# A change to a kernel

A Trainium2 kernel in raw Bass. Each change is traced through the code before it is run; then its result is given, and at the end why.

## The inputs

From the reference program:

~~~python
kernel_name = 'mk_gnn_resnorm_d2_gnn_r32_786f76'
~~~

The reference program's inputs, by name, type and shape:

~~~text
x: float32 [3125, 160]
src: int32 [103125]
dst: int32 [103125]
edge_attr_10: float32 [103125, 10]
edge_attr_4: float32 [103125, 4]
edge_attr_64: float32 [103125, 64]
node_vec1: float32 [3125, 1]
node_vec1_n2: float32 [3125, 1]
node_vec1_n3: float32 [3125, 1]
L0_gnn_lin1_ws: float32 [64, 64]
L0_gnn_lin1_wv: float32 [32, 32]
L0_gnn_fc_w1: float32 [64, 64]
L0_gnn_fc_w2: float32 [64, 224]
L0_gnn_sc_ws: float32 [64, 96]
L0_gnn_sc_wv: float32 [32, 32]
L0_gnn_lin2_ws: float32 [96, 96]
L0_gnn_lin2_wv: float32 [128, 32]
L1_gnn_Ws_sc_a: float32 [64, 64]
L1_gnn_Wv_sc_a: float32 [32, 32]
L1_gnn_Ws_sc_c: float32 [64, 64]
L1_gnn_Wv_sc_c: float32 [32, 32]
L1_gnn_Ws_l1_a: float32 [64, 64]
L1_gnn_Wv_l1_a: float32 [32, 32]
L1_gnn_Ws_l1_c: float32 [64, 64]
L1_gnn_Wv_l1_c: float32 [32, 32]
L1_gnn_W_fc1: float32 [10, 100]
L1_gnn_W_fc2: float32 [100, 192]
L1_gnn_Ws_l2_a: float32 [96, 96]
L1_gnn_Wv_l2_a: float32 [96, 96]
L1_gnn_Ws_l2_c: float32 [96, 96]
L1_gnn_Wv_l2_c: float32 [96, 96]
L1_gnn_Ws_l3: float32 [96, 64]
L1_gnn_Wv_l3: float32 [96, 32]
~~~

## The kernel

This version passes the check below. Parts that the changes do not touch are left out, as marked.

~~~python
import math
from contextlib import ExitStack
import concourse.bass as bass
from concourse import mybir
from concourse.alu_op_type import AluOpType as ALU
F32 = mybir.dt.float32
I32 = mybir.dt.int32
ACT = mybir.ActivationFunctionType
AX = mybir.AxisListType
P = 128
TILE = 128
GROUP = 2 * TILE
Q = 4
ITER = Q * GROUP
# ... lines 15 to 17 left out
NB = 5
S, V = 64, 32
D = S + 3 * V
# ... lines 21 to 68 left out
def gnn_kernel(nc, ins, out, n_nodes, n_edges):
    n_iter = iterations(n_edges)
    n_groups = n_iter * Q
    n_pairs = n_groups // 2
    n_tiles = 2 * n_groups
    n_steps = node_steps(n_nodes)
    n_pad = n_steps * NB * P
    n_win = -(-n_nodes // SUB)
# ... lines 77 to 82 stand in the diff
    L1 = Layer(2, [(S, P, slice(1, 4), 0), (S + P, P, slice(0, 4, 3), 3), (0, S, slice(0, 1), 5)])
    U0, U1 = L0.units, L1.units
    with ExitStack() as ctx:
        def sb(name, shape, dt=F32):
            return ctx.enter_context(nc.sbuf_tensor(name, shape, dt))
        def sem(name):
            return ctx.enter_context(nc.semaphore(name))
# ... lines 90 to 92 left out
        first = sb("first", [1, n_pairs], I32)
# ... lines 94 to 111 left out
        prod = sb("prod", [P, Q, 2, L0.pn])
        rows = sb("rows", [P, Q, 2, D])
# ... lines 114 to 124 left out
        x1 = []
# ... lines 126 to 130 left out
        clear = len(clear_steps)
        x1 = [a for a, _ in x1]
        h_out = sb("h_out", [P, 2, NB, D])
# ... lines 134 to 139 left out
        tv = flat_prod[0:96, o:o + NB * 2 * P].rearrange("p (t m n) -> p t m n", t=NB, m=2)
        ts = flat_rows[:, 0:NB * P].rearrange("p (t n) -> p t n", t=NB)
# ... lines 142 to 149 left out
        base = []
# ... lines 151 to 156 left out
        result = [tile_of(t, L1)[:, 0:D] for t in range(n_rows)]
# ... lines 158 to 162 left out
        stat2 = sb("stat2", [P, n_rows, 2])
        std2 = sb("std2", [P, 3, n_rows])
        zero = sb("zero", [P, 1])
        eps = sb("eps", [P, 1])
        ps = ctx.enter_context(nc.psum_tensor("ps", [P, 8 * 512], F32))
        bank = [ps[:, 512 * b:512 * b + 512] for b in range(8)]
        hid_ps = ps[:, 0:2 * 512]
        AGG_BANK = (1, 3)
        pre_ps = bank[AGG_BANK[0]][:, WIN * U0:WIN * U0 + 192]
        h0_slots = [h_out[:, s] for s in range(2)]
        n0_ps = [ps[:, 512 * b:512 * b + NB * 256].rearrange("p (t c) -> p t c", t=NB)[:, :, 0:D] for b in (0, 3)]
# ... lines 174 to 180 stand in the diff
        dst_landed = sem("dst_landed")
        tables_landed = sem("tables_landed")
        attr_landed = sem("attr_landed")
        bound_ready = sem("bound_ready")
# ... lines 185 to 201 left out
        n0_in = [sem(f"n0_in{j}") for j in range(n_steps)]
# ... lines 203 to 207 left out
        n1_scaled = sem("n1_scaled")
# ... lines 209 to 211 left out
        n1_std = sem("n1_std")
        n1_x1 = sem("n1_x1")
        n1_turned = sem("n1_turned")
# ... lines 215 to 220 stand in the diff
        n1_chain = sem("n1_chain")
        n2_tile = sem("n2_tile")
        n2_read = sem("n2_read")
# ... lines 224 to 228 left out
        n2_out_dve = sem("n2_out_dve")
# ... lines 230 to 234 left out
        def wait(eng, s, value):
            if not isinstance(value, int) or value > 0:
                eng.wait_ge(s, value)
        def hold(eng, s, value):
            if not isinstance(value, int) or value > 0:
                eng.wait_ge(s, value)
# ... lines 241 to 250 stand in the diff
            if count > first:
                with eng.Fori(first, count) as i:
                    body(i)
        def run(eng, a, b, body):
            if b == a + 1:
                body(a)
            elif b > a:
                with eng.Fori(a, b) as i:
                    body(i)
        def with_nodes(eng, end, body):
            for i in range(2):
                body(i)
            a = 2
            for t, i in enumerate(node_at):
                run(eng, a, i, body)
                body(i, node=t)
                a = i + 1
            run(eng, a, end, body)
# ... lines 269 to 301 left out
        bound = setup[0:1, o:o + n_pairs]
        o += n_pairs
        late = setup[0:1, o:o + n_pairs]
# ... lines 305 to 333 left out
        class Link:
            def __init__(self, eng, s, start):
                self.eng, self.s, self.start, self.n = eng, s, start, 0
            def __call__(self, ins_):
                self.n += 1
                ins_.then_inc(self.s, 1)
                self.eng.wait_ge(self.s, self.start + self.n)
        class Edge:
            def __init__(self, n):
# ... lines 343 to 347 left out
                self.rows = [sem(f"e{n}_rows{q}") for q in range(Q)]
                self.hot = sem(f"e{n}_hot")
                self.whot = sem(f"e{n}_whot")
                self.prod = sem(f"e{n}_prod")
# ... lines 352 to 357 left out
                self.added = sem(f"e{n}_added")
                self.window = sem(f"e{n}_window")
        edge = [Edge(0), Edge(1)]
        edge_feats = [ins["edge64"], ins["edge10"]]
        def edge_loads(sp, l, part):
            e = edge[l]
            def nodes(i, par):
                sp.dma_start(idx[:, par], at(ins["src"], i)).then_inc(e.index[par], 16)
            def features(i):
                s = at(edge_feats[l], i)
                if l == 0:
                    sp.dma_start(edge_in[:, 0:512], s).then_inc(e.loaded, 16)
                else:
                    sp.dma_start(edge_in[0:10, 0:512], s[0]).then_inc(e.loaded, 16)
                    sp.dma_start(edge_in[32:42, 0:512], s[1]).then_inc(e.loaded, 16)
            def body(i, par):
                hold(sp, e.mixed, i)
                features(i)
                for q in range(Q):
                    hold(sp, e.rows[q], 32 * i)
                nodes(i + 1, par)
# ... lines 379 to 383 left out
            body(1, 0)
            with sp.Fori(2, n_iter - 2, 2) as i:
                body(i, 1)
                body(i + 1, 0)
            hold(sp, e.mixed, n_iter - 1)
            features(n_iter - 1)
        def edge_gathers(pool, l):
# ... lines 391 to 397 stand in the diff
                            out=rows[:, q, h], out_offset=None, in_=h_dram[l],
                            in_offset=bass.IndirectOffsetOnAxis(ap=idx[:, par, 2 * q + h:2 * q + h + 1], axis=0),
                        ).then_inc(e.rows[q], 16)
            looped2(pool, n_iter, body)
        def edge_silu(act, l, layer):
            e = edge[l]
            wide = P if l == 0 else GROUP
            scale = INV_SQRT(64) if l == 0 else 1.0
            def silu(i, q):
                wait(act, e.weights, (i - 1) * Q + q + 1)
                act.activation(hidden[:, q * wide:(q + 1) * wide], hid_ps[:, q * wide:(q + 1) * wide], ACT.Silu,
                               scale=scale).then_inc(e.hidden, 1)
            def evict(b, slot):
                act.wait_ge(e.zsum, b + 1)
                wait(act, e.agg, b - 1)
                act.activation(part[:, slot, 0:layer.pn], bank[4 + slot][:, 0:layer.pn], ACT.Copy).then_inc(e.part, 1)
            def body(i):
                act.wait_ge(e.mixed, i + 2)
                for q in range(2):
                    silu(i + 1, q)
                if not isinstance(i, int) or i > 0:
                    evict(2 * i - 1, 1)
                for q in range(2, Q):
                    silu(i + 1, q)
                evict(2 * i, 0)
            act.wait_ge(e.mixed, 1)
            for q in range(Q):
                silu(0, q)
            looped(act, n_iter - 1, body)
            evict(2 * n_iter - 3, 1)
            evict(2 * n_iter - 2, 0)
            evict(2 * n_iter - 1, 1)
        def weights_of(l, q):
            b = 2 + 4 * (q % 2)
# ... lines 432 to 437 stand in the diff
            agg = bank[AGG_BANK[l]][:, 0:WIN * layer.units].rearrange("p (n u) -> p n u", u=layer.units)
            def mix(i):
                pe.wait_ge(e.loaded, loads * i + loads)
                wait(pe, e.hidden, Q * i)
                if l == 0:
                    pe.matmul(bank[0], w1_0[:], edge_in[:, 0:512], start=True, stop=True).then_inc(e.mixed, 1)
                else:
                    pe.matmul(bank[0], w1_1[0:10], edge_in[0:10, 0:512], start=True, stop=True)
                    pe.matmul(bank[1], w1_1[32:42], edge_in[32:42, 0:512], start=True,
                              stop=True).then_inc(e.mixed, 1)
            def radial(i, q):
                pe.wait_ge(e.hidden, i * Q + q + 1)
                wait(pe, e.prod, i * Q + q - 1)
                w = weights_of(l, q)
                for h in range(2):
                    if l == 0:
                        r = slice(64 * h, 64 * h + 64)
                        mm = pe.matmul(w[:, h, 0:layer.wn], hidden[r, q * P:(q + 1) * P], w2_0[r], start=True,
                                       stop=True)
                    else:
                        c = (2 * q + h) * P
                        mm = pe.matmul(w[:, h, 0:layer.wn], hidden[:, c:c + P], w2_1[:], start=True, stop=True)
                mm.then_inc(e.weights, 1)
            def tile_sums(slot, summed):
                for t in range(4):
                    mm = pe.matmul(bank[4 + slot][SUB * 4 * t:SUB * 4 * (t + 1), 0:layer.pn],
                                   whot[:, slot, t].rearrange("p n a -> p (n a)"),
                                   prod[:, 2 * slot + t // 2, t % 2, 0:layer.pn], start=True, stop=True)
                mm.then_inc(summed, 1)
            def placed(slot):
                for m, (c, size, attrs, u) in enumerate(layer.chunks):
                    count = len(range(4)[attrs])
                    mm = pe.matmul(agg[0:size, :, u:u + count], part[:, slot, c:c + size], sel[:, slot, :, attrs],
                                   start=(m == 0), stop=(m == len(layer.chunks) - 1), skip_group_check=True)
# ... lines 472 to 478 stand in the diff
                pe.wait_ge(e.part, b + 1)
                pe.wait_ge(e.sel, b + 1)
# ... lines 481 to 487 stand in the diff
                pe.wait_ge(e.sel, b + 1)
                placed(slot)
                hold(pe, e.added, b * n_win + 1)
                with pe.Fori(1, n_win) as v:
                    pe.wait_ge(e.whot, b * n_win + v + 1)
                    tile_sums(slot, e.gsum)
                    pe.wait_ge(e.gpart, b * (n_win - 1) + v)
                    placed(slot)
            def body(i, last=False, node=None):
# ... lines 497 to 503 stand in the diff
                            wait(pe, n2_read, node)
                        node_sums(pe, l, node, pre_ps if l == 0 else bank[7][:, 0:2 * D])
                    if node is not None and slot == 1 and l == 0:
# ... lines 507 to 513 stand in the diff
                        if general:
                            every_window(b - 1, 1 - slot)
                        else:
                            block_sums(b - 1, 1 - slot)
            pe.wait_ge(banks_cleared, l + 1)
            mix(0)
            if general:
                looped(pe, n_iter - 1, body, first=2)
                body(n_iter - 1, last=True)
                every_window(n_pairs - 1, 1)
                pe.wait_ge(e.added, n_pairs * n_win)
                left = 0
            else:
                with_nodes(pe, n_iter - 1, body)
# ... lines 528 to 571 stand in the diff
                x = slice(t % NB * P, t % NB * P + P)
                pe.matmul(o[:, 0:96], xs[:, t // NB, x], self0[0:S, 0:96], start=True, stop=False)
                pe.matmul(o[:, 96:192], xv[:, t // NB, x], self0[0:96, 96:192], start=False, stop=False,
                          skip_group_check=True)
                for u in range(3):
                    pe.matmul(o[:, 96:192], unit(L0, t, u), r0[:, R0A + 96 * u:R0A + 96 * u + 96], start=False,
                              stop=False, skip_group_check=True)
                for u in range(3, 6):
                    b, n = R0B + 192 * (u - 3), 192 if u < 5 else 96
                    pe.matmul(o[:, 0:n], unit(L0, t, u), r0[:, b:b + n], start=False, stop=False,
                              skip_group_check=True)
                pe.matmul(o[:, 96:192], unit(L0, t, 6), r0[:, R0C:R0C + 96], start=False,
                          stop=True, skip_group_check=True)
                pe.matmul(o[:, 0:96], unit(L0, t, 7), r0[:, R0D:R0D + 96], start=False,
                          stop=True).then_inc(n1_tile, 1)
            else:
                pe.wait_ge(comp_placed, 16 * len(comp_parts))
                o = o.rearrange("p (m c) -> p m c", m=2)
                for m, u in enumerate((5, 0, 1, 4)):
                    pe.matmul(o[:, :, 0:S], unit(L1, t, u), r1[:, R1S + 128 * m:R1S + 128 * m + 128],
                              start=(m == 0), stop=(m == 3))
                pe.matmul(o[:, :, S:D], unit(L1, t, 3), r1[:, R1V:R1V + 192], start=True, stop=False)
                for k in range(3):
                    mm = pe.matmul(o[:, :, S + V * k:S + V * k + V], unit(L1, t, k), r1[:, R1W:R1W + 64],
                                   start=False, stop=(k == 2))
                mm.then_inc(n2_tile, 1)
        def node_rows(dve, l, t, o, link):
            if l == 0:
                dve.wait_ge(n1_tile, t + 1)
                dve.tensor_scalar(pre[t // NB][:, t % NB], o, row_scale(coef, t, 0), None,
                                  ALU.mult).then_inc(n1_scaled, 1)
                a, b = t * U0 * P + 288, min((t + 1) * U0 * P, n_pad * U1)
                if a < b:
                    dve.memset(acc[:, a:b], 0.0).then_inc(acc_freed, 1)
                return
            dve.wait_ge(n2_tile, t + 1)
            o = o.rearrange("p (m c) -> p m c", m=2)
            y, r = h_out[:, 0, 0], result[t]
            link(dve.tensor_tensor(base[t], base[t], x1[t // NB][:, t % NB], ALU.add))
            link(dve.scalar_tensor_tensor(out=y, in0=o[:, 0], scalar=row_scale(am, t, 0), in1=base[t], op0=ALU.mult,
                                          op1=ALU.add))
            dve.scalar_tensor_tensor(out=r[:, 0:S], in0=o[:, 1, 0:S], scalar=row_scale(am, t, 1), in1=y[:, 0:S],
                                     op0=ALU.mult, op1=ALU.add)
            dve.scalar_tensor_tensor(out=r[:, S:D].rearrange("p (c i) -> p i c", i=3),
                                     in0=o[:, 1, S:D].rearrange("p (i c) -> p i c", i=3),
                                     scalar=row_scale(am, t, 1),
                                     in1=y[:, S:D].rearrange("p (i c) -> p i c", i=3),
                                     op0=ALU.mult, op1=ALU.add).then_inc(n2_read, 1)
            dve.wait_ge(n2_read, t + 1)
            link(dve.bn_stats(moments[:, 0], r))
            dve.bn_aggr(stat2[:, t], moments[:, 0]).then_inc(n2_var, 1)
        def gated(dve, j, step):
            y = x1[j]
            dve.wait_ge(n1_gates, j + 1)
            dve.tensor_tensor(y[:, :, 0:S], pre[j][:, :, 0:S], gates[j][:, :, 0:S], ALU.mult)
            step(dve.tensor_tensor(
# ... lines 628 to 633 stand in the diff
            for t in range(NB):
                ins_ = dve.bn_stats(moments[:, t], y[:, t])
            step(ins_)
# ... lines 637 to 642 stand in the diff
                ins_ = dve.tensor_scalar(y[:, t], y[:, t], stat[:, t, 0:1], std[:, 1, t:t + 1], ALU.subtract,
                                         ALU.mult)
            step(ins_)
            ac = coef[:, j, 0:2].rearrange("p m t -> p t m")
            wait(dve, n1_turned, j)
            dve.tensor_tensor(zz_s, spread(y[:, :, 0:S], 2, 2), spread(ac, 3, S), ALU.mult)
            dve.tensor_tensor(zz_v, spread(y[:, :, S:D], 2, 2), spread(ac, 3, D - S), ALU.mult).then_inc(n1_x1, 1)
        def edge_vector(dve, l, layer, general):
            e = edge[l]
            U = layer.units
            def weighted_hot(w, slot, hot_slot, count, nodes):
# ... lines 654 to 656 left out
                dve.wait_ge(e.hot, count + 1)
                a = attr[:, 4 * w:4 * w + 4] if isinstance(w, int) else attr[:, bass.ds(w * 4, 4)]
                dve.tensor_tensor(whot[:, slot], spread(hot[:, hot_slot], 3, 4), spread(a, 2, SUB),
                                  ALU.mult).then_inc(e.whot, 1)
# ... lines 661 to 663 left out
            def products(i, q):
                dve.wait_ge(e.rows[q], 32 * i + 32)
                dve.wait_ge(e.weights, i * Q + q + 1)
                w = weights_of(l, q)
                dve.tensor_tensor(prod[:, q, :, 0:2 * S].rearrange("p h (k c) -> p h k c", k=2),
                                  w[:, :, 0:2 * S].rearrange("p h (k c) -> p h k c", k=2),
                                  spread(rows[:, q, :, 0:S], 2, 2), ALU.mult)
                for h in range(2):
                    ins_ = dve.tensor_tensor(
                        prod[:, q, h, 2 * S:layer.pn].rearrange("p (k i c) -> p k i c", k=layer.k, i=3),
                        spread(w[:, h, 2 * S:layer.wn].rearrange("p (k c) -> p k c", k=layer.k), 2, 3),
                        spread(rows[:, q, h, S:D].rearrange("p (i c) -> p i c", i=3), 1, layer.k), ALU.mult)
                ins_.then_inc(e.prod, 1)
            def add(w):
# ... lines 678 to 680 left out
                wait(dve, e.added, w)
                a = acc[:, bass.ds(offset, WIN * U)]
                dve.tensor_tensor(a, a, bank[AGG_BANK[l]][:, 0:WIN * U], ALU.add).then_inc(e.added, 1)
            def every_window(w, slot):
# ... lines 685 to 689 left out
                dve.tensor_tensor(acc[:, 0:WIN * U], acc[:, 0:WIN * U], bank[AGG_BANK[l]][:, 0:WIN * U],
                                  ALU.add).then_inc(e.added, 1)
                dve.wait_ge(e.added, w * n_win + 1)
                dve.tensor_scalar(window[:], window[:], float(SUB), None, ALU.add).then_inc(e.window, 1)
                hold(dve, e.window, w * (n_win + 1) + 2)
                with dve.Fori(1, n_win) as v:
                    count = w * n_win + v
                    weighted_hot(w, slot, 0, count, window[:])
                    dve.wait_ge(e.gsum, w * (n_win - 1) + v)
                    dve.tensor_copy(part[:, slot, 0:layer.pn], bank[4 + slot][:, 0:layer.pn]).then_inc(e.gpart, 1)
                    dve.wait_ge(e.agg, count + 1)
                    a = acc[:, bass.ds(v * (SUB * U), WIN * U)]
                    dve.tensor_tensor(a, a, bank[AGG_BANK[l]][:, 0:WIN * U], ALU.add).then_inc(e.added, 1)
                    dve.wait_ge(e.added, count + 1)
                    dve.tensor_scalar(window[:], window[:], float(SUB), None, ALU.add).then_inc(e.window, 1)
                    dve.wait_ge(e.window, w * (n_win + 1) + v + 2)
            link = Link(dve, n2_chain, 0)
            loop_ps = pre_ps if l == 0 else bank[7][:, 0:2 * D]
            def body(i, node=None):
                for slot in range(2):
# ... lines 710 to 723 stand in the diff
                        node_rows(dve, l, node, loop_ps, link)
# ... lines 725 to 768 stand in the diff
            dve.wait_ge(n2_std, m + 1)
            dve.reciprocal(std2[:, 1, r], std2[:, 0, r]).then_inc(n2_norm, 1)
# ... lines 771 to 784 stand in the diff
            sp.dma_start(weights[:, 0:front], ins["weights"][:, 0:front]).then_inc(front_landed, 16)
            sp.dma_start(coef[:], ins["coef"]).then_inc(coef_landed, 16)
            def load0(j):
                sp.dma_start(xs[:, j], ins["xs"][j]).then_inc(n0_in[j], 16)
                sp.dma_start(xv[:, j], ins["xv"][j]).then_inc(n0_in[j], 16)
            load0(0)
            sp.dma_start(dst_i, ins["dst"]).then_inc(dst_landed, 16)
            for j in range(1, n_steps):
                load0(j)
            sp.dma_start(iota[:], ins["iota"]).then_inc(tables_landed, 16)
            sp.dma_start(ident[:], ins["ident"]).then_inc(tables_landed, 16)
            for j in range(n_steps):
                hold(sp, n0_out, j + 1)
                sp.dma_start(step_rows(h_dram[0])[j], h0_slots[j % 2]).then_inc(n0_stored[j % 2], 16)
            edge_loads(sp, 0, 0)
            edge_loads(sp, 0, 1)
            sp.wait_ge(r1_cleared, 1)
            sp.wait_ge(comp_scaled, 3)
            for tile, s in comp_parts:
                sp.dma_start(tile, s).then_inc(comp_placed, 16)
            def load_rows1(j):
                sp.dma_start(x_rows[:, j % 2], step_rows(ins["x_rows"])[j]).then_inc(n1_x_rows[j % 2], 16)
            for j in range(min(2, n_steps)):
# ... lines 808 to 820 stand in the diff
                a, k = tiles.start, len(tiles)
                s = acc[:, a * U1 * P:(a + k) * U1 * P].rearrange("p (t c) -> p t c", t=k)[:, :, 0:D]
                d = out[a * P:(a + k) * P].rearrange("(t p) c -> p t c", p=P)
                sp.dma_start(d, s).then_inc(n2_stored, 16)
            stores = 0
            for tiles, done in ((by_dve, n2_out_dve), (by_act, n2_out_act), (by_pool, n2_out_pool)):
                for a in range(tiles.start, tiles.stop, 5):
                    b = min(a + 5, tiles.stop)
                    hold(sp, done, b - tiles.start)
                    store2(range(a, b))
                    stores += 1
            for t in range(early, n_rows):
                hold(sp, n2_out_late, t - early + 1)
                store2(range(t, t + 1))
                stores += 1
# ... lines 836 to 846 stand in the diff
            edge_gathers(pool, 0)
            pool.wait_ge(n1_stored[0], 16 * (n_steps - n_steps // 2))
            pool.wait_ge(n1_stored[1], 16 * (n_steps // 2))
            edge_gathers(pool, 1)
            if early:
                pool.wait_ge(n2_norm, 2)
                for t in by_pool:
                    pool.tensor_scalar(result[t], result[t], stat2[:, t, 0:1], std2[:, 1, t:t + 1], ALU.subtract,
                                       ALU.mult).then_inc(n2_out_pool, 1)
        zero_parts = n_rows + n_steps
        @block.scalar
        def _(act):
            act.wait_ge(zero_ready, 1)
            for t in range(n_rows):
                act.activation(tile_of(t, L0), zero[:].to_broadcast([P, U0 * P]), ACT.Copy).then_inc(acc_zeroed, 1)
            act.wait_ge(n0_in[n_steps - 1], 32)
# ... lines 863 to 865 left out
            def gate(j):
                act.wait_ge(n1_scaled, NB * j + NB)
                act.activation(gates[j], pre[j][:, :, 0:96], ACT.Sigmoid).then_inc(n1_gates, 1)
# ... lines 869 to 874 stand in the diff
                    s = step_of(j)[:, 0:k, 0:288]
                    act.activation(s, spread(zero[:].to_broadcast([P, k]), 2, 288), ACT.Copy).then_inc(acc_zeroed, 1)
                else:
                    act.sem_inc(acc_zeroed, 1)
# ... lines 879 to 903 stand in the diff
                act.activation(std2[:, 0, r.start:r.stop], stat2[:, r.start:r.stop, 1], ACT.Sqrt,
                               bias=eps[:]).then_inc(n2_std, 1)
                if r.stop == early:
                    act.wait_ge(n2_norm, 2)
                    for t in by_act:
                        act.activation(result[t], result[t], ACT.Identity, bias=std2[:, 2, t:t + 1],
                                       scale=std2[:, 1, t:t + 1]).then_inc(n2_out_act, 1)
        def branched(eng, edges, l, layer):
            eng.wait_ge(flag_ready, 1)
# ... lines 913 to 918 left out
        def _(pe):
# ... lines 920 to 924 left out
            for j in range(n_steps):
                pe.wait_ge(n0_in[j], 32)
                wait(pe, n0_out, j - 1)
# ... lines 928 to 942 left out
            pe.wait_ge(n0_out, n_steps)
# ... lines 944 to 947 left out
        def _(dve):
# ... lines 949 to 952 left out
            link = Link(dve, setup_step, 1)
# ... lines 954 to 957 left out
            dve.tensor_scalar(lin0[0:S, 0:S], lin0[0:S, 0:S], INV_SQRT(S), None, ALU.mult).then_inc(front_scaled, 1)
            dve.tensor_scalar(lin0[0:96, 96:192], lin0[0:96, 96:192], INV_SQRT(V), None,
                              ALU.mult).then_inc(front_scaled, 1)
# ... lines 961 to 972 left out
            for t in range(4):
                r = slice(WIN * t, WIN * t + WIN)
                link(dve.tensor_tensor(shift[r, :], heads[r, :, t], heads[r, :, 0], ALU.subtract))
            link(dve.tensor_scalar(far, rel_flat, (SUB - 1) / 2, 2.0 / SUB, ALU.subtract, ALU.mult))
            link(dve.tensor_tensor(far, far, far, ALU.mult))
            link(dve.tensor_reduce(far_pair[:, 0:1], far, AX.X, ALU.max))
            room = WIN - SUB
            link(dve.tensor_scalar(far_shift, shift[:], room / 2, 2.0 / (room + 1), ALU.subtract, ALU.mult))
# ... lines 981 to 987 stand in the diff
            for j in range(n_steps):
                dve.wait_ge(n0_mm, j + 1)
                wait(dve, n0_stored[j % 2], 16 * (j // 2))
                dve.tensor_tensor(h0_slots[j % 2], n0_ps[j % 2], spread(coef[:, j, 0], 2, D),
                                  ALU.mult).then_inc(n0_out, 1)
            dve.wait_ge(far_turned, 1)
            link(dve.tensor_reduce(far_row, far_turn_ps, AX.X, ALU.max))
            link(dve.tensor_scalar(flag_far, far_row, 1.0, None, ALU.is_gt))
# ... lines 996 to 1006 left out
            dve.tensor_scalar(comp[0:64, :], comp_ps[0:64], g, None, ALU.mult).then_inc(comp_scaled, 1)
            dve.tensor_scalar(comp[64:96, 0:128], comp_ps[64:96, 0:128], g * INV_SQRT(3), None,
                              ALU.mult).then_inc(comp_scaled, 1)
            dve.tensor_scalar(comp[64:96, 128:192], comp_ps[64:96, 128:192], g, None,
                              ALU.mult).then_inc(comp_scaled, 1)
            dve.memset(bank[AGG_BANK[0]], 0.0).then_inc(banks_cleared, 1)
            dve.wait_ge(weights_landed, 16)
            for tile, factor in scaled:
                dve.tensor_scalar(tile, tile, factor, None, ALU.mult).then_inc(weights_scaled, 1)
            dve.wait_ge(weights_scaled, len(scaled))
            for tile, factor in signed:
                dve.tensor_scalar(tile, tile, factor, None, ALU.mult).then_inc(weights_scaled, 1)
            dve.wait_ge(acc_zeroed, n_rows)
            dve.wait_ge(tables_landed, 32)
            dve.wait_ge(attr_landed, 16)
# ... lines 1022 to 1029 stand in the diff
    import numpy as np
    tiles = {name: np.zeros((P, cols), np.float32) for name, cols in WEIGHTS.items()}
    def put(name, row, col, block):
# ... lines 1033 to 1066 left out
def kernel(x, src, dst, edge_attr_10, edge_attr_4, edge_attr_64, node_vec1, node_vec1_n2, node_vec1_n3, **weights):
# ... lines 1068 to 1072 left out
    n_iter = iterations(e)
    e_pad = n_iter * ITER
    n_steps = node_steps(n)
# ... lines 1076 to 1083 left out
    turned = x_rows.reshape(n_steps, NB * P, D).transpose(0, 2, 1)
# ... lines 1085 to 1108 left out
~~~

## The check

Each version is built for the chip and then run in the instruction-level simulator with its race detector on. The run must end, and the outputs must be finite and agree with the reference within bounds. A version can fail by a data race, a semaphore race, a deadlock, NaN or inf, wrong values, a read of memory that it has not written, or a refusal by the build. The simulator fills memory that was never written with NaN and refuses most reads of bytes that still belong to an earlier tile.

## Change 1, to the kernel above

~~~diff
--- before.py
+++ after.py
@@ -77,6 +77,11 @@
     n_rows = n_pad // P
     node_at = node_iterations(n_nodes, n_edges, n_iter, n_pad)
     early = len(node_at)
+    ahead = int(early < n_rows and 2 * ITER // 4 * (n_pairs - 1) >= -(-(early + 1) * P * n_edges // n_nodes) + ITER)
+    last_q = min(Q, max(1, -(-(n_edges - (n_iter - 1) * ITER) // GROUP)))
+    n_prod = n_iter * Q - Q + last_q
+    def groups(i):
+        return range(last_q if isinstance(i, int) and i == n_iter - 1 else Q)
     assert n_iter >= 4 and n_nodes + WIN - 1 <= n_pad
     L0 = Layer(3, [(S, P, slice(1, 4), 0), (S + P, P, slice(1, 4), 3), (S + 2 * P, 96, slice(0, 1), 6),
                    (0, S, slice(0, 1), 7)])
@@ -174,7 +179,6 @@
         far_turn_ps, flag_ps = bank[6][0:1, 0:P], bank[6][:, 320:321]
         comp_ps = bank[6][0:96, P:P + 192]
         turned = ps[:, 3 * 512:3 * 512 + NB * 3 * P].rearrange("p (t k c) -> p t k c", t=NB, k=3)
-        LIN_BANKS = (7, 0, 1, 2, 7)
         h_dram = [nc.dram_tensor(f"h{l}_rows", [n_pad, D], F32).ap() for l in range(2)]
         first_landed = sem("first_landed")
         coef_landed = sem("coef_landed")
@@ -215,6 +219,10 @@
         n1_copied = sem("n1_copied")
         n1_lin = sem("n1_lin")
         n1_lin_used = sem("n1_lin_used")
+        n1_last_act = sem("n1_last_act")
+        n1_last_dve = sem("n1_last_dve")
+        n1_base_dve = sem("n1_base_dve")
+        n1_base_act = sem("n1_base_act")
         n1_stored = [sem(f"n1_stored{p}") for p in range(2)]
         zero_ready = sem("zero_ready")
         acc_freed = sem("acc_freed")
@@ -241,10 +249,12 @@
                 eng.sem_inc(passed, 1)
         def looped2(eng, count, body):
             body(0, 0)
-            if count > 1:
-                with eng.Fori(1, count - 1, 2) as i:
+            if count > 3:
+                with eng.Fori(1, count - 3, 2) as i:
                     body(i, 1)
                     body(i + 1, 0)
+            body(count - 2, 1)
+            body(count - 1, 0)
         def looped(eng, count, body, first=1):
             for i in range(first):
                 body(i)
@@ -391,7 +401,7 @@
             e = edge[l]
             def body(i, par):
                 hold(pool, e.index[par], 8 * i + 16 - 8 * par)
-                for q in range(Q):
+                for q in groups(i):
                     hold(pool, e.prod, i * Q + q - Q + 1)
                     for h in range(2):
                         pool.indirect_dma_start(
@@ -432,6 +442,8 @@
             if l == 1:
                 return ps[:, 512 * b:512 * b + 2 * L1.wn].rearrange("p (h c) -> p h c", h=2)
             return ps[:, 512 * b:512 * b + 1024].rearrange("p (h c) -> p h c", h=2)
+        def products_of(b):
+            return min(2 * b + 2, n_prod) if isinstance(b, int) else 2 * b + 2
         def edge_tensor(pe, l, layer, general):
             e = edge[l]
             loads = 16 if l == 0 else 32
@@ -472,7 +484,7 @@
                 mm.then_inc(e.agg, 1)
             def block_sums(b, slot):
                 pe.wait_ge(e.whot, b + 1)
-                pe.wait_ge(e.prod, 2 * b + 2)
+                pe.wait_ge(e.prod, products_of(b))
                 wait(pe, e.part, b - 1)
                 tile_sums(slot, e.zsum)
             def block_placed(b, slot):
@@ -481,7 +493,7 @@
                 wait(pe, e.added, b)
                 placed(slot)
             def every_window(b, slot):
-                pe.wait_ge(e.prod, 2 * b + 2)
+                pe.wait_ge(e.prod, products_of(b))
                 pe.wait_ge(e.whot, b * n_win + 1)
                 tile_sums(slot, e.zsum)
                 pe.wait_ge(e.part, b + 1)
@@ -497,7 +509,8 @@
                 begun = not isinstance(i, int) or i > 0
                 for slot in range(2):
                     b = 2 * i + slot
-                    radial(i, 2 * slot)
+                    if 2 * slot in groups(i):
+                        radial(i, 2 * slot)
                     if node is not None and slot == 0:
                         pe.wait_ge(e.added, b - 2)
                         if l == 1:
@@ -507,7 +520,8 @@
                         pe.wait_ge(n1_scaled, node + 1)
                     if not general and begun:
                         block_placed(b - 2, slot)
-                    radial(i, 2 * slot + 1)
+                    if 2 * slot + 1 in groups(i):
+                        radial(i, 2 * slot + 1)
                     if slot == 0 and not last:
                         mix(i + 1)
                     if slot == 1 or begun:
@@ -528,44 +542,54 @@
                 body(n_iter - 1, last=True)
                 block_placed(n_pairs - 2, 0)
                 block_sums(n_pairs - 1, 1)
+                left = early + ahead
+                if ahead:
+                    pe.wait_ge(e.added, n_pairs - 1)
+                    if l == 1:
+                        wait(pe, n2_read, early)
+                    node_sums(pe, l, early, late_sums(l, early))
                 block_placed(n_pairs - 1, 1)
                 pe.wait_ge(e.added, n_pairs)
-                left = early
             if l == 1:
                 for t in range(left, n_rows):
-                    wait(pe, n2_read, t if t == left else t - 1)
-                    node_sums(pe, 1, t, bank[6 + t % 2][:, 0:2 * D])
+                    wait(pe, n2_read, t - ahead if t == left else t - 1)
+                    node_sums(pe, 1, t, late_sums(1, t))
                 return
-            first_steps = clear if not general else 0
-            for t in range(left, n_rows):
-                wait(pe, n1_scaled, t if t == left else t - 1)
-                node_sums(pe, 0, t, late_pre(t))
-                if t == left and first_steps:
-                    turn(pe, 0)
-            pe.wait_ge(n1_scaled, n_rows)
             for j in range(n_steps):
-                if j or not first_steps:
-                    turn(pe, j)
+                if j == 1 or general or not clear:
+                    for t in range(left, n_rows):
+                        wait(pe, n1_scaled, t)
+                        node_sums(pe, 0, t, late_sums(0, t))
+                    left = n_rows
+                turn(pe, j)
                 linears(pe, j)
         def turn(pe, j):
             pe.wait_ge(n1_x1, j + 1)
-            wait(pe, n1_copied, 2 * j)
+            wait(pe, n1_copied, 4 * j)
             for t in range(NB):
                 pe.transpose(turned[0:96, t, 1], zz_v[:, t, 0], ident[:])
                 pe.transpose(turned[0:96, t, 2], zz_v[:, t, 1], ident[:])
                 mm = pe.transpose(turned[:, t, 0], zz[:, t, 0:2 * S], ident[:])
             mm.then_inc(n1_turned, 1)
+        def lin_banks(j):
+            return (7, 0, 1, 2, 7) if j == n_steps - 1 else (7, 0, 1, 7, 0)
         def linears(pe, j):
-            pe.wait_ge(n1_copied, 2 * j + 2)
+            final = j == n_steps - 1
+            used = {0: NB * j - NB + 4, 1: NB * j, 2: NB * j - NB + 3, 3: NB * j + 1, 4: NB * j + 2}
+            if final:
+                used[3], used[4] = 0, NB * j + 1
+                pe.wait_ge(n1_scaled, n_rows)
             for t in range(NB):
-                wait(pe, n1_lin_used, j * NB + 1 if t == NB - 1 else j * NB - NB + t + 1 if t else j * NB)
-                o = bank[LIN_BANKS[t]][:, 0:2 * D].rearrange("p (m c) -> p m c", m=2)
+                if t in (0, 2):
+                    pe.wait_ge(n1_copied, 4 * j + t + 2)
+                wait(pe, n1_lin_used, used[t])
+                o = bank[lin_banks(j)[t]][:, 0:2 * D].rearrange("p (m c) -> p m c", m=2)
                 pe.matmul(o[:, :, 0:S], ts[:, t], lin1s[:], start=True, stop=True)
                 pe.matmul(o[:, :, S:D], tv[:, t, 0], lin1v[0:96, 0:192], start=True, stop=False)
                 pe.matmul(o[:, :, S:D], tv[:, t, 1], lin1v[0:96, 192:384], start=False,
                           stop=True).then_inc(n1_lin, 1)
-        def late_pre(t):
-            return bank[(7, 2)[t % 2]][:, 0:192]
+        def late_sums(l, t):
+            return bank[2][:, 0:192] if l == 0 else bank[6 + t % 2][:, 0:2 * D]
         def node_sums(pe, l, t, o):
             if l == 0:
                 pe.wait_ge(weights_scaled, len(scaled) + len(signed))
@@ -628,6 +652,8 @@
                 y[:, :, S:D].rearrange("p t (i c) -> p t i c", i=3),
                 pre[j][:, :, 96:192].rearrange("p t (i c) -> p t i c", i=3),
                 spread(gates[j][:, :, S:96], 2, 3), ALU.mult))
+        def summed(dve, j, step):
+            y = x1[j]
             dve.wait_ge(n1_x_rows[j % 2], 16 * (j // 2) + 16)
             dve.tensor_tensor(y, y, x_rows[:, j % 2], ALU.add).then_inc(n1_summed, 1)
             dve.wait_ge(n1_summed, j + 1)
@@ -637,6 +663,8 @@
             for t in range(NB):
                 ins_ = dve.bn_aggr(stat[:, t], moments[:, t])
             ins_.then_inc(n1_var, 1)
+        def normed(dve, j, step):
+            y = x1[j]
             dve.wait_ge(n1_std, j + 1)
             step(dve.reciprocal(std[:, 1], std[:, 0]))
             for t in range(NB):
@@ -710,14 +738,16 @@
                     w = i * 2 + slot
                     begun = not isinstance(i, int) or i > 0
                     if general:
-                        products(i, 2 * slot)
-                        products(i, 2 * slot + 1)
+                        for q in (2 * slot, 2 * slot + 1):
+                            if q in groups(i):
+                                products(i, q)
                         if slot == 1 or begun:
                             every_window(w - 1, 1 - slot)
                         continue
                     if begun:
                         dve.wait_ge(e.zsum, w - 1)
-                    products(i, 2 * slot)
+                    if 2 * slot in groups(i):
+                        products(i, 2 * slot)
                     weighted_hot(w, slot, slot, w, iota[:, 0:SUB])
                     if node is not None and slot == 0 and l == 0:
                         dve.wait_ge(e.agg, w - 1)
@@ -725,44 +755,70 @@
                     if begun:
                         add(w - 2)
                     placement(w, slot)
-                    products(i, 2 * slot + 1)
+                    if 2 * slot + 1 in groups(i):
+                        products(i, 2 * slot + 1)
                 if node is not None and l == 1:
                     node_rows(dve, l, node, loop_ps, link)
             if general:
-                looped(dve, n_iter, body, first=2)
+                looped(dve, n_iter - 1, body, first=2)
+                body(n_iter - 1)
                 every_window(n_pairs - 1, 1)
                 left = 0
             else:
-                with_nodes(dve, n_iter, body)
+                with_nodes(dve, n_iter - 1, body)
+                body(n_iter - 1)
                 for w in range(n_pairs - 2, n_pairs):
                     add(w)
                 left = early
-                if l == 1:
-                    normal(dve, 0)
             if l == 1:
                 for t in range(left, n_rows):
-                    node_rows(dve, 1, t, bank[6 + t % 2][:, 0:2 * D], link)
+                    if not general and t == early:
+                        deviation2(dve, 0)
+                    node_rows(dve, 1, t, late_sums(1, t), link)
+                    if not general and t == early:
+                        scalings2(dve)
                 if general:
-                    normal(dve, 0)
-                normal(dve, 1)
+                    deviation2(dve, 0)
+                    scalings2(dve)
+                deviation2(dve, 1)
                 return
             step = Link(dve, n1_chain, 0)
             dve.wait_ge(comp_placed, 16 * len(comp_parts))
-            gated_steps = 0
-            for t in range(left, n_rows):
-                if not general and gated_steps < min(2, clear):
-                    gated(dve, gated_steps, step)
-                    gated_steps += 1
-                node_rows(dve, 0, t, late_pre(t), link)
-            for j in range(gated_steps, n_steps):
-                gated(dve, j, step)
+            late = list(range(left, n_rows))
+            def scale_late(k):
+                while late and k:
+                    t = late.pop(0)
+                    node_rows(dve, 0, t, late_sums(0, t), link)
+                    k -= 1
+            if general or not clear:
+                scale_late(n_rows)
+            gated(dve, 0, step)
+            summed(dve, 0, step)
+            for j in range(n_steps):
+                if j + 1 == max(clear - 1, 1):
+                    scale_late(n_rows)
+                if j + 1 < n_steps:
+                    gated(dve, j + 1, step)
+                normed(dve, j, step)
+                if j == 0:
+                    scale_late(ahead)
+                if j + 1 < n_steps:
+                    summed(dve, j + 1, step)
+            j = n_steps - 1
+            for t in (1, 3):
+                dve.wait_ge(n1_lin, NB * j + t + 1)
+                ins_ = dve.tensor_copy(h_out[:, j % 2, t], bank[lin_banks(j)[t]][:, 0:D])
+            ins_.then_inc(n1_last_dve, 1)
+            for t in (1, 3):
+                ins_ = dve.tensor_copy(base[NB * j + t], bank[lin_banks(j)[t]][:, D:2 * D])
+            ins_.then_inc(n1_base_dve, 1)
         halves = [range(0, early), range(early, n_rows)]
         halves = [r for r in halves if len(r)]
         share = -(-early // 5)
         by_pool = range(0, share)
         by_act = range(share, 3 * share if 3 * share < early else early)
         by_dve = range(by_act.stop, early)
-        def normal(dve, m):
+        def deviation2(dve, m):
             if m >= len(halves):
                 return
             r = slice(halves[m].start, halves[m].stop)
@@ -771,14 +827,14 @@
             dve.wait_ge(n2_norm, 2 * m + 1)
             dve.scalar_tensor_tensor(out=std2[:, 2, r], in0=stat2[:, r, 0], scalar=-1.0, in1=std2[:, 1, r],
                                      op0=ALU.mult, op1=ALU.mult).then_inc(n2_norm, 1)
-            if m == 0 and early:
-                for t in by_dve:
-                    dve.tensor_scalar(result[t], result[t], stat2[:, t, 0:1], std2[:, 1, t:t + 1], ALU.subtract,
-                                      ALU.mult).then_inc(n2_out_dve, 1)
             if r.stop == n_rows:
                 for t in range(early, n_rows):
                     dve.tensor_scalar(result[t], result[t], stat2[:, t, 0:1], std2[:, 1, t:t + 1], ALU.subtract,
                                       ALU.mult).then_inc(n2_out_late, 1)
+        def scalings2(dve):
+            for t in by_dve:
+                dve.tensor_scalar(result[t], result[t], stat2[:, t, 0:1], std2[:, 1, t:t + 1], ALU.subtract,
+                                  ALU.mult).then_inc(n2_out_dve, 1)
         @block.sync
         def _(sp):
             sp.dma_start(first_i, ins["first"]).then_inc(first_landed, 16)
@@ -808,13 +864,18 @@
                 load_rows1(j)
             hold(sp, edge[0].mixed, n_iter)
             for q in range(Q):
-                hold(sp, edge[0].rows[q], 32 * n_iter)
+                hold(sp, edge[0].rows[q], 32 * (n_iter if q < last_q else n_iter - 1))
             edge_loads(sp, 1, 0)
             for j in range(n_steps):
                 if j + 2 < n_steps:
                     hold(sp, n1_summed, j + 1)
                     load_rows1(j + 2)
-                hold(sp, n1_lin_used, NB * j + NB)
+                if j < n_steps - 1:
+                    hold(sp, n1_lin_used, NB * j + NB)
+                else:
+                    hold(sp, n1_lin_used, NB * j + 1)
+                    hold(sp, n1_last_act, 1)
+                    hold(sp, n1_last_dve, 1)
                 sp.dma_start(step_rows(h_dram[1])[j], h_out[:, j % 2]).then_inc(n1_stored[j % 2], 16)
             edge_loads(sp, 1, 1)
             def store2(tiles):
@@ -836,11 +897,11 @@
             sp.wait_ge(n2_stored, 16 * stores)
         @block.gpsimd
         def _(pool):
-            edges = [2 * i - 2 for i in node_at]
+            edges = [2 * i - 2 for i in node_at] + [n_pairs - 1] * ahead
             pool.memset(bound, 0.0).then_inc(bound_ready, 1)
             pool.wait_ge(bound_ready, 1)
             for t, w in enumerate(edges):
-                pool.memset(bound[:, w:edges[t + 1] if t + 1 < early else n_pairs],
+                pool.memset(bound[:, w:edges[t + 1] if t + 1 < len(edges) else n_pairs],
                             float((t + 1) * P)).then_inc(bound_ready, 1)
             pool.wait_ge(n0_stored[0], 16 * (n_steps - n_steps // 2))
             pool.wait_ge(n0_stored[1], 16 * (n_steps // 2))
@@ -869,6 +930,7 @@
             def deviation(j):
                 act.wait_ge(n1_var, j + 1)
                 act.activation(std[:, 0], stat[:, :, 1], ACT.Sqrt, bias=eps[:]).then_inc(n1_std, 1)
+            def clear_step(j):
                 cols = min(n_pad * U1 - j * NB * U0 * P, NB * U0 * P)
                 k = -(-cols // (U0 * P))
                 if k > 0:
@@ -879,25 +941,41 @@
             def turned_to_sbuf(j):
                 act.wait_ge(n1_turned, j + 1)
                 wait(act, n1_lin, NB * j)
-                act.activation(ts, turned[:, :, 0], ACT.Copy).then_inc(n1_copied, 1)
-                act.activation(tv, turned[0:96, :, 1:3], ACT.Copy).then_inc(n1_copied, 1)
+                for r in (slice(0, 2), slice(2, NB)):
+                    act.activation(ts[:, r], turned[:, r, 0], ACT.Copy).then_inc(n1_copied, 1)
+                    act.activation(tv[:, r], turned[0:96, r, 1:3], ACT.Copy).then_inc(n1_copied, 1)
             def collect(j):
                 wait(act, n1_stored[j % 2], 16 * (j // 2))
-                for t in range(NB):
+                if j < n_steps - 1:
+                    for t in range(NB):
+                        act.wait_ge(n1_lin, j * NB + t + 1)
+                        o = bank[lin_banks(j)[t]]
+                        act.activation(h_out[:, j % 2, t], o[:, 0:D], ACT.Copy)
+                        act.activation(base[j * NB + t], o[:, D:2 * D], ACT.Copy).then_inc(n1_lin_used, 1)
+                    return
+                act.wait_ge(n1_lin, j * NB + 1)
+                o = bank[lin_banks(j)[0]]
+                act.activation(h_out[:, j % 2, 0], o[:, 0:D], ACT.Copy)
+                act.activation(base[j * NB], o[:, D:2 * D], ACT.Copy).then_inc(n1_lin_used, 1)
+                for t in (2, 4):
                     act.wait_ge(n1_lin, j * NB + t + 1)
-                    o = bank[LIN_BANKS[t]]
-                    act.activation(h_out[:, j % 2, t], o[:, 0:D], ACT.Copy)
-                    act.activation(base[j * NB + t], o[:, D:2 * D], ACT.Copy).then_inc(n1_lin_used, 1)
-            for j in range(clear):
+                    ins_ = act.activation(h_out[:, j % 2, t], bank[lin_banks(j)[t]][:, 0:D], ACT.Copy)
+                ins_.then_inc(n1_last_act, 1)
+                for t in (2, 4):
+                    ins_ = act.activation(base[j * NB + t], bank[lin_banks(j)[t]][:, D:2 * D], ACT.Copy)
+                ins_.then_inc(n1_base_act, 1)
+            for j in range(max(clear, 1)):
                 gate(j)
+            deviation(0)
             for j in range(n_steps):
-                if j >= clear:
-                    gate(j)
-                deviation(j)
-                if j:
-                    collect(j - 1)
                 turned_to_sbuf(j)
-            collect(n_steps - 1)
+                if j + 1 == max(clear - 1, 1):
+                    for k in range(max(clear, 1), n_steps):
+                        gate(k)
+                if j + 1 < n_steps:
+                    deviation(j + 1)
+                collect(j)
+                clear_step(j)
             edge_silu(act, 1, L1)
             for m, r in enumerate(halves):
                 act.wait_ge(n2_var, r.stop)
@@ -981,7 +1059,7 @@
             link(dve.tensor_tensor(far_shift, far_shift, far_shift, ALU.mult))
             link(dve.tensor_reduce(far_pair[:, 1:2], far_shift, AX.X, ALU.max))
             dve.tensor_reduce(far_max, far_pair, AX.X, ALU.max).then_inc(far_found, 1)
-            dve.wait_ge(bound_ready, early + 1)
+            dve.wait_ge(bound_ready, early + ahead + 1)
             link(dve.tensor_tensor(late, bound, first_f.rearrange("o (w t) -> o w t", t=4)[:, :, 0], ALU.subtract))
             link(dve.tensor_reduce(late_max, late, AX.X, ALU.max))
             link(dve.tensor_scalar(flag_late, late_max, 0.0, None, ALU.is_gt))
@@ -1022,8 +1100,9 @@
             branched(dve, edge_vector, 0, L0)
             dve.wait_ge(acc_zeroed, zero_parts)
             dve.wait_ge(acc_freed, len([t for t in range(n_rows) if t * U0 * P + 288 < n_pad * U1]))
-            dve.wait_ge(n1_copied, 2 * n_steps)
-            dve.wait_ge(n1_lin_used, NB * n_steps)
+            dve.wait_ge(n1_copied, 4 * n_steps)
+            dve.wait_ge(n1_lin_used, NB * n_steps - NB + 1)
+            dve.wait_ge(n1_base_act, 1)
             dve.memset(bank[AGG_BANK[1]], 0.0).then_inc(banks_cleared, 1)
             branched(dve, edge_vector, 1, L1)
 def placed_weights(given):
~~~

### Trace

1. Hunks, in order.
- Constants: `ahead`, `last_q`, `n_prod`, `groups(i)`.
- `LIN_BANKS` goes; semaphores `n1_last_act`, `n1_last_dve`, `n1_base_dve`, `n1_base_act` arrive.
- `looped2` peels its last two trips; gathers, radial and products loop over `groups(i)`; `products_of` caps waits on `e.prod`.
- PE tail: one node tile `early` before the last placement; late L0 tiles use bank 2 only and move to step `j == 1`; `turn` and `linears` take 4 copies per step and new banks.
- DVE: `gated` split into `gated`/`summed`/`normed`; late scaling moves; the last step's tiles 1 and 3 are copied by DVE.
- `normal` becomes `deviation2` and `scalings2`.
- SP: `rows` waits; the last store waits on `n1_lin_used`, `n1_last_act`, `n1_last_dve`.
- Pool: an additional `bound` interval. ACT: reordered gate, deviation, collect and clear.
- DVE between the layers: counts 4·n_steps, NB·n_steps−NB+1, and `n1_base_act`.

2. Skipped groups. Take `last_q = 2`: the last trip increments `e.prod` to 4·n_iter−2 = `n_prod`. Pair n_pairs−1 asks min(4·n_iter, n_prod), which is reachable. `tile_sums` then reads `prod[:, 2..3]` from the previous trip, so the bytes are written and finite. Whether the padded `attr` is zero lies in omitted host lines. SP's `32 * (n_iter if q < last_q else n_iter - 1)` matches two gathers of 16 per group per trip. The skipped `hidden` groups are still produced by ACT, and PE's later use of bank 0 follows `n1_copied`, issued on ACT's strict FIFO after those reads. The counts agree.

3. `looped2`: count 6 gives 0, then the Fori (1,2), then peeled 4 (parity 0?) and 5. `eng.Fori(1, count - 3, 2)` with count 6 gives trips at 1 only (pair 1,2), leaving 3. This needs correcting by parity.

4. Correction of step 3: the old range `Fori(1, count - 1, 2)` covers all pairs only for even count, and SP's `Fori(2, n_iter - 2, 2)` also presumes even n_iter. For count 6, Fori(1,3,2) runs 1 and 2, leaving 3. The old Fori(1,5,2) ran i=1,3, so 1..4, and left 5; the old body therefore covered 5 trips of 6 unless the range is stop-inclusive or count is odd. With an odd count 7: the old one ran i=1,3,5, thus 1..6, complete; the new one runs i=1,3, thus 1..4, then 5 and 6 with parities 1 and 0. So n_iter odd is consistent with the passing code. SP for 7 runs body(1,0), then 2..5 by i=2,4 loading indices up to 6. The peel is exact.

5. The early extra tile. PE has passed `block_sums(n_pairs - 1, 1)`, hence every product has read its weights, so bank 2 (L0) and bank 6 (L1) are free; bank 7 (L1), which holds the loop's node sums, is freed by the wait for `n2_read` at `early`. It waits `e.added` ≥ n_pairs−1, which DVE reaches from `add(n_pairs - 2)`; that add needs only the preceding placement. The remaining window is guarded by the added `bound` interval, and DVE waits `early + ahead + 1`, equal to one memset plus len(edges). For L1, the next tile uses the other bank and waits `n2_read` at t−ahead = early; the following one waits t−1. No bank is overwritten unread.

6. `linears` banks at step j≥1, (7,0,1,7,0). Bank 7 for t=0 was last read as t=3 of j−1, count 5j−1, and `used[0]` is 5j−1. t=1 needs 5j, t=2 needs 5j−2, t=3 needs 5j+1, t=4 needs 5j+2; all are stated. On the final step, bank 2 waits `n1_scaled` n_rows and t=4 waits 5j+1. `turned` covers columns 1536 to 3455, banks 3 to 6, which are disjoint from these.

7. Does late scaling deadlock? PE does late tiles before `turn(pe, 1)`; DVE does them at `j + 1 == max(clear - 1, 1)`. For clear = 3 that is j=1: DVE has issued `normed(0)`, so PE has finished `turn` 0 and `linears` 0 (ACT's `deviation(1)` needs only `summed(1)`), and both meet. For clear = 4, `normed(1)` needs `n1_std` 2 and `n1_turned` 1, both available; they meet at j=2. For clear = 1 or 2 DVE would wait on `n1_tile` before `normed(0)` while PE waits for `n1_x1` 1: a cycle if late tiles beyond `ahead` exist. For clear ≥ 5, `normed(2)` waits `n1_std` 3, which ACT issues after `n1_turned` 2, behind PE's late tiles: also a cycle. The value of `clear` comes from omitted lines, so this is conditional.

8. Statistics buffers. `summed(j+1)` rewrites `stat` after `normed(j)` on the same queue, and `normed(j)` waited `n1_std`, so ACT has read `stat`. `deviation(j+1)` waits `n1_var` j+2, after DVE read `std[:, 0]`. `zz` is rewritten only after `n1_turned` j. These close.

9. The last step's split of `collect`. Which lines guard `h_out[:, j % 2]` before it is rewritten? Store j−2 reads that slot: `sp.dma_start(step_rows(h_dram[1])[j], h_out[:, j % 2]).then_inc(n1_stored[j % 2], 16)`. ACT guards itself: `wait(act, n1_stored[j % 2], 16 * (j // 2))`. The new DVE copy is preceded only by `dve.wait_ge(n1_lin, NB * j + t + 1)` and writes `h_out[:, j % 2, t]` for t = 1 and 3.

10. Can ACT's wait reach DVE indirectly? Take n_steps = 5, j = 4, slot 0, needing `n1_stored[0]` ≥ 32. DVE waits `n1_lin` 22. PE's t=1 waits `n1_copied` 18 and `n1_lin_used` 20; the 20th comes from `collect(3)`, whose own wait was `n1_stored[1]` ≥ 16, i.e. store 1. ACT's `turned_to_sbuf(4)` precedes `collect(4)` in its queue, so `n1_copied` does not carry the wait for slot 0. For t=3 `used[3] = 0` and the second copy wait is `n1_copied` 20, again issued before `collect(4)`. Only t=4 waits 21, which follows ACT's guarded copy, and DVE does not wait for t=4.

11. Another carrier? `n1_x_rows` for row step 4 is loaded by SP before store 2 is issued (`load_rows1(j + 2)` precedes the store in that trip). No added DVE line waits `n1_stored`, and the unchanged printed `gated`, `summed` and `normed` lines do not. Store 2's DMA read is thus unordered with DVE's write; the Trainium skill's DMA page gives only the completion semaphore as the order. With j = n_steps−1 ≥ 2 the pair exists.

12. Remaining places: `n1_base_dve` is waited by nobody, but its copies precede the DVE memset that raises `banks_cleared`, and DVE later waits its own `e.added`, so `base` and banks 0 and 2 are ordered by its FIFO. `base`'s placement is in omitted lines. `n1_lin_used` ends at NB·n_steps−NB+1, as SP's last store and DVE between the layers ask.

13. Ranking: the unordered `h_out` rewrite holds for any n_steps of at least 3; the scaling cycle depends on an unseen `clear`. The forecast is a data race between the store of step n_steps−3 and the DVE copies into the same `h_out` slot, with deadlock as the second possibility.

Verdict before the run: it fails with a data race (chance of passing: 24 in 100).

### Result

The version failed with a data race.

~~~text
RaceCondition: Single-core race (core 0)
WRITE(h_out) without proper synchronization with prior op READ(h_out) that updates n1_stored0 to 32, but this WRITE only waited on n1_stored0 >= 16. The prior op is SDMA packets on HWDGE queue of SP (qSPDynamicHW) engines 0,1,2,3,4,5,6,7,8,9,10,11,12,13,14,15 (#245 on engine 0).
Prior Instruction I-202 :  SP DMACopy out=[dt.float32@h1_rows_set+204800:[[160, 128], [20480, 5], [1, 160]]] in=[dt.float32@h_out_set:[[1600, 128], [160, 5], [1, 160]]] queue=qSPDynamicHW mode=Copy oob_is_err=True cce_op=AluOpType.bypass single_packet=False ant_dge_precooked=True  update:S[n1_stored0]+=16
Current Instruction I-15183 : DVE TensorCopy wait:S[n1_lin]>=22 out=[dt.float32@h_out_set+160:[[1600, 128], [1, 160]]] in=[dt.float32@ps_set:[[4096, 128], [1, 160]]] 
~~~

## Trying a fix

Steps 9 to 11 found this fault. The prior READ is store 2, raising `n1_stored0` to 32; the current WRITE is DVE's tile 1 copy, `n1_lin` >= 22 giving j = 4. DVE needs ACT's slot guard itself, before both `h_out` copies.

~~~diff
--- before.py
+++ after.py
@@ -806,4 +806,5 @@
                     summed(dve, j + 1, step)
             j = n_steps - 1
+            wait(dve, n1_stored[j % 2], 16 * (j // 2))
             for t in (1, 3):
                 dve.wait_ge(n1_lin, NB * j + t + 1)
~~~

At j = 4 the wait asks `n1_stored[0]` for 32, stores 0 and 2 complete, before either copy writes slot 0. SP issues store 2 without needing the last DVE copies, so no cycle forms. Store 4 waits for `n1_last_dve`, after this wait, so its increment cannot confuse the count. The run already reached the last step, which makes the scaling deadlock unlikely. The remaining risk is a hidden fault in layer 1 or in `base` placement. Chance of passing: 84 in 100.

The patched version passed the check.

The run confirms that DVE's missing slot guard was the fault, and that the added wait closes no cycle on this input; the patched version was not run on a chip. The patch cures the fault and keeps the split of the last step, giving up only the overlap of DVE's copies of that step with an unfinished store 2. The order of late scaling and gates for other values of `clear` stays unmended and unproven.

## Why change 1 failed

The change moved tiles 1 and 3 of the last step from ACT to DVE, but left the slot guard in ACT's `collect`. In the original kernel ACT made all five copies behind that wait. The 16 that DVE does inherit fits `collect(2)`.

The rule comes from the message, and the Trainium skill's DMA page agrees: only the full completion count shows a DMA has finished. On a chip a slow store 2 could send step 4's rows to `h1_rows`, so harm is possible, though that store may issue once `n1_lin_used` reaches 15, while DVE's copy needs 20; not run.

The trace in hindsight. The forecast was right, and steps 9 to 11 decided it. The result settles that no printed or omitted line carries the wait.

Step 3's "4 (parity 0?)" is false: `body(count - 2, 1)` gives parity 1. Step 4's opening is false too: the old `Fori(1, count - 1, 2)` and SP's `Fori(2, n_iter - 2, 2)` cover every trip only for odd counts, as that step's own examples of 6 and 7 then show.

Step 7 rests on the omitted value of `clear`, and misses a cycle: with `clear` 0 or 1 ACT issues `gate(1)` only after `turned_to_sbuf(0)`, while DVE's `gated(1)` precedes `normed(0)`, so that cycle needs no late tiles. The cycle that step 7 names for `clear` of 5 or more needs at least two late tiles beyond `ahead`, since PE issues the first of them without waiting for a further scaling. The failing run reached step 4's copies and the patched version ran to the end, so this input did not meet these cycles. The patched version keeps their lines as they were.

To carry over. When part of a buffer's writes moves from one engine to another, list each wait the old engine made before writing and check that the new engine makes it, or inherits it through a semaphore raised after that wait. Here the DMA store two steps earlier could still be reading the same `h_out` slot.
